# A change to a kernel

A Trainium2 kernel in raw Bass. Each change is traced through the code before it is run; then its result is given, and at the end why.

## The inputs

From the reference program:

~~~python
kernel_name = 'mk_adaln_d1_jaxref_r8_2eb056'
~~~

The reference program's inputs, by name, type and shape:

~~~text
L0_attn_x: float32 [2, 1024, 128]
L0_attn_W_dq: float32 [128, 32]
L0_attn_W_uq: float32 [32, 128]
L0_attn_W_dkv: float32 [128, 32]
L0_attn_W_uk: float32 [32, 128]
L0_attn_W_uv: float32 [32, 128]
L0_attn_W_o: float32 [128, 128]
L0_ffn_Wr1: float32 [128, 32]
L0_ffn_br1: float32 [32]
L0_ffn_Wr2: float32 [32, 8]
L0_ffn_br2: float32 [8]
L0_ffn_Ws1: float32 [128, 512]
L0_ffn_bs1: float32 [512]
L0_ffn_Ws2: float32 [512, 128]
L0_ffn_bs2: float32 [128]
L0_ffn_We1: float32 [8, 128, 512]
L0_ffn_be1: float32 [8, 512]
L0_ffn_We2: float32 [8, 512, 128]
L0_ffn_be2: float32 [8, 128]
L0_c: float32 [2, 128]
L0_wmod: float32 [128, 768]
~~~

## The kernel

This version passes the check below. Parts that the changes do not touch are left out, as marked.

~~~python
from contextlib import ExitStack
import concourse.bass as bass
from concourse import mybir
ALU = mybir.AluOpType
ACT = mybir.ActivationFunctionType
AX_X = mybir.AxisListType.X
F32 = mybir.dt.float32
BF16 = mybir.dt.bfloat16
U32 = mybir.dt.uint32
I32 = mybir.dt.int32
P = 128
LOWEST = -3.0e38
ONES2 = 1.0019378662109375
EPS = 1e-5
HQ = 4
DK = 8
VW = 32
CROSS = 72
HALF = 512
QW = HQ * HALF
NBUF = 5
def max_units():
    out = []
    for c in range(2):
        for i in range(4 * c, 4 * c + 4):
            w = P * (i - 4 * c + 1)
            n = HALF // w if w < 384 else 1
            if c:
                out += [(c, i, h, 1, 0, HALF, False, 0) for h in range(HQ)]
            out += [(c, i, h, n, HALF * c, w, True, c) for h in range(0, HQ, n)]
    return out
def score_units():
    out = []
    for c in range(2):
        for j in range(4 * c + 4):
            q0 = max(HALF * c, P * j)
            w = HALF * (c + 1) - q0
            n = HALF // w if w < 384 else 1
            out += [(c, j, h, n, q0, w, P * j == q0) for h in range(0, HQ, n)]
    return out
MAXU = max_units()
SCORE = score_units()
NM = len(MAXU)
NU = len(SCORE)
GROUPS = [(c, j) for c in range(2) for j in range(4 * c + 4)]
NG = len(GROUPS)
LAST_MAX = [max(k for k, m in enumerate(MAXU) if m[0] == c) for c in range(2)]
FIRST_SCORE = [min(k for k, u in enumerate(SCORE) if u[0] == c) for c in range(2)]
LAST_SCORE = [max(k for k, u in enumerate(SCORE) if u[0:2] == g) for g in GROUPS]
FIRST_OF = [min(k for k, u in enumerate(SCORE) if u[0:2] == g) for g in GROUPS]
LAST_GROUP = [max(k for k, g in enumerate(GROUPS) if g[0] == c) for c in range(2)]
AHEAD = 20
CATCH_UP = 10
SPLIT = 5
LAG = 3
OUT = 3
BETWEEN = {(0, 7): ("xturn", 2, 0), (0, 10): ("xturn", 3, 0),
           (1, 2): ("proj", 4, 0), (1, 9): ("proj", 5, 0), (1, 16): ("proj", 6, 0), (1, 23): ("proj", 7, 0),
           (1, 27): ("val", 2, 0), (1, 31): ("val", 3, 0), (2, 3): ("mod", 0, 0), (2, 9): ("gates", 0, 0)}
HI_AT, RES_AT, MID_AT, LOW_AT = 2, 3, 6, 7
def attention_order(tasks):
    order = []
    maxes = [(t, k) for t in range(tasks) for k in range(NM)]
    turns = []
    outs = []
    group = 0
    def turn_due():
        for x in turns:
            x[0] -= 1
        while turns and turns[0][0] <= 0:
            order.append(("turn", *turns.pop(0)[1]))
    def next_max():
        turn_due()
        if maxes:
            t, k = maxes.pop(0)
            order.append(("max", t, k))
            if (t, k) in BETWEEN:
                order.append(BETWEEN[t, k])
            if k in LAST_MAX:
                turns.append([SPLIT, (t, LAST_MAX.index(k))])
    for _ in range(AHEAD):
        next_max()
    for g in range(tasks * NU):
        order.append(("score", g // NU, g % NU))
        for _ in range(3 if g < CATCH_UP else 1):
            next_max()
        while group < tasks * NG and NU * (group // NG) + LAST_SCORE[group % NG] <= g - LAG:
            order.append(("weigh", group // NG, group % NG))
            if group % NG in LAST_GROUP:
                outs.append((g + OUT, (group // NG, LAST_GROUP.index(group % NG))))
            group += 1
        while outs and outs[0][0] <= g:
            order.append(("out", *outs.pop(0)[1]))
    while group < tasks * NG:
        order.append(("weigh", group // NG, group % NG))
        if group % NG in LAST_GROUP:
            outs.append((0, (group // NG, LAST_GROUP.index(group % NG))))
        group += 1
    order += [("out", *x) for _, x in outs]
    return order
def adaln_layer(nc, x, cT, wmod, wdqT, wdkvT, wuq, wuk, wuv, wo, wr1, br1, wr2, br2,
                ws1, ws2, bs2, we1, we2, be2, b1T, out):
    B, S, C = x.shape
    assert (B, S, C) == (2, 1024, 128)
    NT = B * S // P
    NE = we1.shape[0]
    FF = ws1.shape[1]
    NF = FF // P
    NQ = 16 // HQ
    T = B * NQ
    ORDER = attention_order(T)
    AUX = [x for x in ORDER if x[0] not in ("score", "weigh", "xturn")]
    PLACE = {x: a for a, x in enumerate(AUX)}
    DIAGONAL = [(t, k) for t in range(T) for k in range(NM) if MAXU[k][6]]
    RING = 3
    NLOAD = 9
    STEPS = 4
    FIRST_STEPS = 2
    TOK = B * S
    ROUTED = (2 * TOK + NE * (P - 1)) // P
    ROWS = 8
    PIECES = [(c, kind, f) for c in range(FIRST_STEPS, 4) for kind in ("up", "down") for f in range(4)]
    PIECE_AT = {2 * m + 1: piece for m, piece in enumerate(PIECES)}
    assert max(PIECE_AT) < ROUTED - 2
    FREE = 8
    YLAG = 9
    with ExitStack() as ctx:
        def sb(name, shape, dt):
            return ctx.enter_context(nc.sbuf_tensor(name, shape, dt))
        def sem(name):
            return ctx.enter_context(nc.semaphore(name))
        sc = ctx.enter_context(nc.psum_tensor("sc", [P, RING, 512], F32))
        mx = ctx.enter_context(nc.psum_tensor("mx", [P, RING, 512], F32))
        oacc = ctx.enter_context(nc.psum_tensor("oacc", [P, 2, 512], F32))
        aux = mx[:, 1:3, :]
        bank = [sc[:, 0, :], sc[:, 1, :], sc[:, 2, :], mx[:, 0, :]]
# ... lines 137 to 151 left out
        after = sb("after", [P, HQ, P], BF16)
# ... lines 153 to 175 left out
        mxp = sb("mxp", [P, 2, 2, HQ, 4], F32)
        negm = sb("negm", [P, 2, HQ * 4], F32)
        negr = sb("negr", [P, 2, HQ * 4], F32)
        neg3 = sb("neg3", [P, 2, 3, HQ * 4], BF16)
        negT = sb("negT", [3 * HQ * 4, 2, P], BF16)
# ... lines 181 to 203 left out
        TW = 2 * NT * ROUTED
# ... lines 205 to 236 left out
        before = spare[:, 0, 128:128 + NE * NE].rearrange("p (a e) -> p a e", e=NE)
# ... lines 238 to 256 left out
        NH = HQ * NQ
        kd = nc.dram_tensor("k_parts", [B, 3, DK, NH, S], BF16, kind="Internal").ap()
        qd = nc.dram_tensor("q_parts", [B, 2, 3, DK, NH, HALF], BF16, kind="Internal").ap()
        hd = nc.dram_tensor("hidden_rows", [TOK, C], F32, kind="Internal").ap()
        yd = nc.dram_tensor("token_results", [2 * TOK + ROUTED * P, C], F32, kind="Internal").ap()
# ... lines 262 to 281 left out
        QK = [(b, kq, half) for b in range(B) for half in range(2) for kq in range(2)]
        done = lambda b, kq, half: QK.index((b, kq, half)) + 1
        qk_bank = [bank[2], oacc[:, 0, :], oacc[:, 1, :]]
        gate_bank = [aux[:, 0, :], oacc[:, 1, :]]
        STATS = [slice(0, 4), slice(4, 8), slice(8, 16)]
        def place_of(t):
            return (t + 1) % 3, t // NQ, t % NQ
        @block.sync
        def _(sp):
            xv = x.rearrange("b (n p) c -> p (b n) c", p=P)
            def load_x(g):
                sp.dma_start(x_sb[:, 4 * g:4 * g + 4, :], xv[:, 4 * g:4 * g + 4, :]).then_inc(x_in[g], 16)
# ... lines 294 to 304 left out
            def store_first(half):
                cols = slice(HALF * half, HALF * half + HALF)
                for kq in range(2):
                    for part in range(3):
                        sp.wait_ge((s["hi_ready"], s["mid_ready"], s["lo_ready"])[part], done(0, kq, half))
                        dst = qd[0, half, part, :, 0:HQ, :] if kq else kd[0, part, :, 0:HQ, cols]
                        sp.dma_start(dst.rearrange("d h n -> h d n"),
                                     parts[0:HQ * DK, kq, part, cols]).then_inc(s[("k_out", "q_out")[kq]], 16)
            def store_parts(b):
                h0 = 0 if b else HQ
                for part in range(3):
                    sp.wait_ge((s["hi_ready"], s["mid_ready"], s["lo_ready"])[part], done(b, 0, 1))
                    sp.dma_start(kd[b, part, :, h0:NH, :].rearrange("d h n -> h d n"),
                                 parts[DK * h0:P, 0, part, b * S:(b + 1) * S]).then_inc(parts_out[b], 16)
                for part in range(3):
                    sp.wait_ge((s["hi_ready"], s["mid_ready"], s["lo_ready"])[part], done(b, 1, 1))
                    for c in range(2):
                        cols = slice(b * S + HALF * c, b * S + HALF * c + HALF)
                        sp.dma_start(qd[b, c, part, :, h0:NH, :].rearrange("d h n -> h d n"),
                                     parts[DK * h0:P, 1, part, cols]).then_inc(parts_out[b], 16)
            def load_k(t, cols, sem):
                r3, b, u = place_of(t)
                src = kd[b, :, :, HQ * u:HQ * u + HQ, cols].rearrange("a d h n -> (a d) h n")
                for a in range(3):
                    sp.dma_start(S3[24 * a:24 * a + 24, r3, 0, :].rearrange("r (h n) -> r h n", h=HQ)[:, :, cols],
                                 src).then_inc(sem, 16)
            def load_q(t, c, sem):
                r3, b, u = place_of(t)
                for a in range(3):
                    src = qd[b, c, a, :, HQ * u:HQ * u + HQ, :].rearrange("d h n -> d (h n)")
                    sp.dma_start(S3[24 * a:24 * a + 24, r3, 1, QW * c:QW * c + QW],
                                 src.unsqueeze(0).broadcast_to([3, DK, QW])).then_inc(sem, 16)
            def load(t):
                r3, b, _ = place_of(t)
                sp.wait_ge(parts_out[b], 16 * 9)
                if t >= 3:
                    sp.wait_ge(s["score_ready"], NU * (t - 2))
                load_k(t, slice(0, S), s_in[r3])
                for c in range(2):
                    load_q(t, c, s_in[r3])
            def neg_rows(t, c):
                r3, _, _ = place_of(t)
                sp.wait_ge(s["aux_free"], PLACE["turn", t, c] + 1)
                sp.dma_start(S3[CROSS:CROSS + 3, r3, 1, QW * c:QW * c + QW].rearrange("r (s q) -> r s q", q=P),
                             negT[:, c, :]).then_inc(s["negrow"], 16)
# ... lines 350 to 366 left out
            for t in range(1, T):
                for c in range(2):
                    neg_rows(t, c)
                    if t == 2 and c == 0:
                        store_parts(1)
                if t + 2 < T:
                    load(t + 2)
            sp.wait_ge(s["score_ready"], NU * (T - 1))
            sp.dma_start(weights[:, :, 0:FF], we1.rearrange("e c f -> c e f")).then_inc(s["ew_in"], 16)
            for f in range(NF):
# ... lines 377 to 392 left out
        def _(pool):
            link = [0]
            def chained(ins):
                link[0] += 1
                ins.then_inc(s["chain_p"], 1)
                pool.wait_ge(s["chain_p"], link[0])
# ... lines 399 to 414 left out
            def low(n, r):
                b, kq, half = QK[n]
                cols = slice(b * S + 512 * half, b * S + 512 * half + 512)
                pool.wait_ge(s["mid_ready"], n + 1)
                pool.tensor_tensor(parts[:, kq, 2, cols], r, parts[:, kq, 1, cols],
                                   ALU.subtract).then_inc(s["lo_ready"], 1)
                pool.wait_ge(s["lo_ready"], n + 1)
            def residue(n):
                b, kq, half = QK[n]
                cols = slice(b * S + 512 * half, b * S + 512 * half + 512)
                pool.wait_ge(s["aux_free"], PLACE["proj", n, 0] + 1)
                pool.wait_ge(s["hi_ready"], n + 1)
                pool.tensor_tensor(raw[n % 4], raw[n % 4], parts[:, kq, 0, cols],
                                   ALU.subtract).then_inc(s["r1b_ready"], 1)
            for n in range(4):
                low(n, r1[:, n % 2, :])
            chained(pool.memset(vb[:, :, :, :, :], 0.0))
            chained(pool.memset(vb[:, :, :, :, DK:DK + 1], 1.0))
            chained(pool.memset(wgt[:, :, NE:NE + 1], 1.0))
            chained(pool.memset(ones[:, :], 1.0))
            chained(pool.memset(chosen[:, 0:NE], 0.0))
            chained(pool.memset(upper[:, :], 1.0))
            chained(pool.affine_select(out=upper[:, :], in_=upper[:, :], compare_op=ALU.is_ge, fill=0.0,
                                       base=-1, pattern=[[1, P]], channel_multiplier=-1))
            chained(pool.memset(lower[:, :, :], 1.0))
            chained(pool.affine_select(out=lower[:, :, :], in_=lower[:, :, :], compare_op=ALU.is_ge, fill=0.0,
                                       base=-1, pattern=[[1, NE], [-1, NE]], channel_multiplier=0))
            chained(pool.iota(thr[:, :], pattern=[[P, NT]], base=0, channel_multiplier=0,
                              allow_small_or_imprecise_dtypes=True))
            chained(pool.iota(num[:, :], pattern=[[1, P]], base=0, channel_multiplier=0,
                              allow_small_or_imprecise_dtypes=True))
            chained(pool.iota(pnum[:, :], pattern=[[0, 1]], base=0, channel_multiplier=2 * NT,
                              allow_small_or_imprecise_dtypes=True))
            chained(pool.iota(knum[:, :, :], pattern=[[1, 2], [2, NT]], base=1, channel_multiplier=0,
                              allow_small_or_imprecise_dtypes=True))
            chained(pool.iota(nowhere[:, :], pattern=[[P, ROUTED]], base=2 * TOK + 1, channel_multiplier=1,
                              allow_small_or_imprecise_dtypes=True))
            def split_max(t, c):
                pool.wait_ge(s["negm_ready"], 2 * t + c + 1)
                chained(pool.tensor_copy(neg3[:, c, 0, :], negm[:, c, :]))
                chained(pool.tensor_tensor(negr[:, c, :], negm[:, c, :], neg3[:, c, 0, :], ALU.subtract))
                chained(pool.tensor_copy(neg3[:, c, 1, :], negr[:, c, :]))
                pool.tensor_tensor(neg3[:, c, 2, :], negr[:, c, :], neg3[:, c, 1, :],
                                   ALU.subtract).then_inc(s["neg3_ready"], 1)
            def values(t):
                _, b, u = place_of(t)
                if b == 0:
                    pool.wait_ge(s["v_done"], 2)
                else:
                    pool.wait_ge(s["aux_free"], PLACE["val", 3, 0] + 1)
                if t >= 2:
                    pool.wait_ge(s["pv_done"], NG * (t - 1))
                src = valt[:, 8 * b:8 * b + 8, HQ * DK * u:HQ * DK * u + HQ * DK]
                pool.tensor_copy(vb[:, t % 2, :, :, 0:DK],
                                 src.rearrange("p j (h d) -> p j h d", h=HQ)).then_inc(s["vb_ready"], 1)
            split = []
            for kind, t, k in ORDER:
                if kind == "max" and k == 0:
                    values(t)
                elif kind == "max" and k in LAST_MAX:
                    split_max(t, LAST_MAX.index(k))
                elif kind == "proj":
                    split.append((t, 0))
                elif kind == "score":
                    for n, step in split:
                        if step == RES_AT:
                            residue(n)
                        elif step == LOW_AT:
                            low(n, raw[n % 4])
                    split = [(n, step + 1) for n, step in split if step < LOW_AT]
            pool.wait_ge(s["score_ready"], NU * T)
            pool.memset(r1T[32:33, :], 1.0).then_inc(s["pad_ready"], 1)
            def gather(i):
                if i >= FREE:
                    pool.wait_ge(s["xt_ready"], i - FREE + 1)
                pool.indirect_dma_start(xrow[:, i % FREE, :], None, hd,
                                        bass.IndirectOffsetOnAxis(ap=inv[:, i:i + 1], axis=0)
                                        ).then_inc(rows_in[i % FREE], 16)
            def scatter(i):
                pool.wait_ge(s["y_done"], i + 1)
                pool.indirect_dma_start(yd, bass.IndirectOffsetOnAxis(ap=goal[:, i:i + 1], axis=0),
                                        yst[:, i % ROWS, :], None).then_inc(y_stored[i % ROWS], 16)
            pool.wait_ge(s["inv_ready"], 1)
            pool.wait_ge(s["h2_out"], 16)
            for i in range(ROUTED + YLAG):
                if i < ROUTED:
                    gather(i)
                if i == YLAG:
                    pool.wait_ge(s["goal_ready"], 1)
                if i >= YLAG:
                    scatter(i - YLAG)
        @block.scalar
        def _(act):
# ... lines 508 to 512 left out
            def root(k):
                ns = STATS[k]
                act.wait_ge(s["var_ready"], k + 1)
                act.activation(std[:, ns], var[:, ns], ACT.Sqrt).then_inc(s["std_ready"], 1)
            def h_out(g):
                act.wait_ge(s["xT_ready"], g + 1)
                if g == 0:
                    act.wait_ge(s["mod_done"], 1)
                act.activation(hT[:, 512 * g:512 * g + 512], bank[g % 2], ACT.Identity,
                               bias=modT[:, 0, g // 2:g // 2 + 1],
                               scale=scl[:, 0, g // 2:g // 2 + 1]).then_inc(s["hT_ready"], 1)
            def hi(n):
                b, kq, half = QK[n]
                if n < 4:
                    act.wait_ge(s["qk_ready"], n + 1)
                else:
                    act.wait_ge(s["aux_free"], PLACE["proj", n, 0] + 1)
                act.activation(parts[:, kq, 0, b * S + 512 * half:b * S + 512 * half + 512],
                               qk_bank[n % 3] if n < 4 else raw[n % 4], ACT.Copy).then_inc(s["hi_ready"], 1)
            def mid(n):
                b, kq, half = QK[n]
                if n < 4:
                    act.wait_ge(s["r1_ready"], n + 1)
                else:
                    act.wait_ge(s["r1b_ready"], n - 3)
                act.activation(parts[:, kq, 1, b * S + 512 * half:b * S + 512 * half + 512], r1[:, n % 2, :] if n < 4 else raw[n % 4],
                               ACT.Copy).then_inc(s["mid_ready"], 1)
            def v_out(g):
                act.wait_ge(s["v_ready"], g + 1)
                act.activation(
                    valt[:, 4 * g:4 * g + 4, :], bank[g].rearrange("p (n c) -> p n c", n=4),
                    ACT.Copy).then_inc(s["v_done"], 1)
# ... lines 545 to 559 left out
            def normalise(n):
                act.activation(xn[:, n, :], x_sb[:, n, :], ACT.Identity, bias=shift[:, n:n + 1], scale=rst[:, n:n + 1]
                               ).then_inc(s["xn_ready"], 1)
# ... lines 563 to 567 left out
            def exps(t, k):
                c, j, h, n, q0, w, _ = SCORE[k]
                g = NU * t + k
                group = NG * t + GROUPS.index((c, j))
                if h == 0 and group >= NBUF:
                    act.wait_ge(s["pv_done"], group - NBUF + 1)
                act.wait_ge(s["score_ready"], g + 1)
                src = sc[:, g % RING, 0:n * w].rearrange("p (h n) -> p h n", h=n)
                at = q0 - HALF * c
                act.activation(pr[:, group % NBUF, h:h + n, at:at + w], src, ACT.Exp,
                               scale=float(DK) ** -0.5).then_inc(s["exp_done"], 1)
            def o_out(t, c):
                act.wait_ge(s["pv_done"], NG * t + LAST_GROUP[c] + 1)
                if t >= 1:
                    act.wait_ge(s["aux_ready"], PLACE["out", t - 1, c] + 1)
                act.activation(osb[:, c, :], oacc[:, c, :], ACT.Copy).then_inc(s["o_done"], 1)
            weighed = []
            split = []
            for kind, t, k in ORDER:
                if kind == "score":
# ... lines 588 to 593 left out
                    split = [(n, step + 1) for n, step in split if step < MID_AT]
                    if weighed and weighed[0][0] <= NU * t + k:
                        o_out(*weighed.pop(0)[1])
                    at = NU * t + k
                elif kind == "proj":
                    split.append((t, 0))
                elif kind == "weigh" and k in LAST_GROUP:
                    weighed.append((at + 1, (t, LAST_GROUP.index(k))))
            for _, x in weighed:
                o_out(*x)
# ... lines 604 to 616 left out
            def silu(c):
                for f in range(NF):
                    act.wait_ge(s["up_ready"], NF * c + f + 1)
                    act.activation(sT[:, c, f, 0:512], bank[f], ACT.Silu,
                                   bias=shared_bias[:, f:f + 1]).then_inc(s["silu_done"], 1)
            def wt_out(g):
                act.wait_ge(s["wt_ready"], g + 1)
                act.activation(wT[:, 512 * g:512 * g + 512], gate_bank[g % 2][0:NE + 1, :], ACT.Copy
                               ).then_inc(s["wT_ready"], 1)
# ... lines 626 to 639 left out
            def silu_tile(i):
                act.wait_ge(s["up_ready"], NF * FIRST_STEPS + i + 1)
                if i >= 2:
                    act.wait_ge(s["dn_ready"], FIRST_STEPS + i - 1)
                for f in range(NF):
                    ins = act.activation(hid[:, i % 2, P * f:P * f + P], sc[:, i % 2, P * f:P * f + P], ACT.Silu,
                                         bias=bcur[:, i % FREE, f:f + 1])
                ins.then_inc(s["silu_done"], 1)
            def silu_piece(c, f):
                act.wait_ge(s["shared_up"], NF * (c - FIRST_STEPS) + f + 1)
                act.activation(sT[:, c % 2, f, 0:512], bank[2], ACT.Silu, bias=shared_bias[:, f:f + 1]
                               ).then_inc(s["shared_silu"], 1)
            def y_copy(i):
                act.wait_ge(s["dn_ready"], FIRST_STEPS + i + 1)
                if i >= ROWS:
                    act.wait_ge(y_stored[i % ROWS], 16 * (i // ROWS))
                act.activation(yst[:, i % ROWS, :], oacc[:, i % 2, 0:P], ACT.Copy).then_inc(s["y_done"], 1)
# ... lines 657 to 670 left out
        def _(dve):
            link = [0]
            def chained(ins):
                link[0] += 1
                ins.then_inc(s["chain_v"], 1)
                dve.wait_ge(s["chain_v"], link[0])
            def tile_stats(n):
                dve.bn_stats(stats[:, n, :], x_sb[:, n, :])
            def rstd(ns, wait):
                dve.wait_ge(*wait)
                chained(dve.reciprocal(rst[:, ns], std[:, ns]))
                chained(dve.tensor_tensor(nwt[:, ns], rst[:, ns], rst[:, ns], ALU.mult))
                chained(dve.tensor_tensor(nwt[:, ns], nwt[:, ns], var[:, ns], ALU.mult))
                chained(dve.scalar_tensor_tensor(out=nwt[:, ns], in0=nwt[:, ns], scalar=-0.5, in1=half3[:, ns],
                                                 op0=ALU.mult, op1=ALU.add))
                chained(dve.tensor_tensor(rst[:, ns], rst[:, ns], nwt[:, ns], ALU.mult))
            def aggregate(ns, done):
                ins = None
                for n in ns:
                    ins = dve.bn_stats(stats[:, n, :], x_sb[:, n, :])
                chained(ins)
                for n in ns:
                    ins = dve.bn_aggr(mv[:, n, :], stats[:, n, :])
                chained(ins)
                dve.tensor_tensor(var[:, ns[0]:ns[-1] + 1], mv[:, ns[0]:ns[-1] + 1, 1], eps[:, ns[0]:ns[-1] + 1],
                                  ALU.add).then_inc(done, 1)
            def normalise(n, done):
                dve.tensor_scalar(xn[:, n, :], x_sb[:, n, :], mv[:, n, 0:1], rst[:, n:n + 1], ALU.subtract,
                                  ALU.mult).then_inc(done, 1)
            def residue(n):
                b, kq, half = QK[n]
                dve.wait_ge(s["hi_ready"], n + 1)
                if n >= 2:
                    dve.wait_ge(s["lo_ready"], n - 1)
                dve.tensor_tensor(r1[:, n % 2, :], qk_bank[n % 3],
                                  parts[:, kq, 0, b * S + 512 * half:b * S + 512 * half + 512],
                                  ALU.subtract).then_inc(s["r1_ready"], 1)
# ... lines 708 to 715 left out
            chained(dve.tensor_copy(modT[:, 0:2, :], aux[:, 1, 0:2 * B].rearrange("p (j b) -> p j b", b=B)))
            dve.tensor_scalar(scl[:, 0, :], modT[:, 1, :], 1.0, None, ALU.add).then_inc(s["mod_done"], 1)
            dve.wait_ge(s["comp_ready"], 1)
            dve.tensor_copy(wqkv[:, :, :], aux[:, 0, 0:384].rearrange("p (a c) -> p a c", a=3)).then_inc(s["wqkv_ready"], 1)
# ... lines 720 to 732 left out
            dve.scalar_tensor_tensor(out=shift[:, STATS[2]], in0=mv[:, STATS[2], 0], scalar=-1.0, in1=rst[:, STATS[2]],
                                     op0=ALU.mult, op1=ALU.mult).then_inc(s["shift_ready"], 1)
            def raw_out(n, a):
                dve.wait_ge(s["aux_ready"], a + 1)
                dve.tensor_copy(raw[n % 4], mx[:, a % RING, :]).then_inc(s["aux_free"], 1)
            def value_out(g, a):
                dve.wait_ge(s["aux_ready"], a + 1)
                dve.tensor_copy(valt[:, 4 * g:4 * g + 4, :], mx[:, a % RING, :].rearrange("p (n c) -> p n c", n=4)
                                ).then_inc(s["aux_free"], 1)
            def mod_out(a):
                dve.wait_ge(s["aux_ready"], a + 1)
                chained(dve.tensor_copy(modT[:, 2:6, :], mx[:, a % RING, 0:4 * B].rearrange("p (j b) -> p j b", b=B)))
                dve.tensor_scalar(scl[:, 1, :], modT[:, 4, :], 1.0, None, ALU.add).then_inc(s["aux_free"], 1)
                for b in range(B):
                    ins = dve.tensor_copy(csB[:, b, :], cs[:, b:b + 1].broadcast_to([P, P]))
                ins.then_inc(s["csb_ready"], 1)
            def gates_out(a):
                dve.wait_ge(s["lo_ready"], 8)
                dve.wait_ge(s["aux_ready"], a + 1)
                gps = mx[:, a % RING, :].rearrange("p (k b c) -> p k b c", k=2, b=B)
                chained(dve.tensor_scalar(gsgn, gps, 0.0, 2.0, ALU.is_ge, ALU.mult))
                chained(dve.tensor_scalar(gsgn, gsgn, -1.0, None, ALU.add))
                chained(dve.tensor_tensor(gabs, gps, gsgn, ALU.mult))
                dve.scalar_tensor_tensor(out=gB[:, :, :, :], in0=gabs, scalar=0.25, in1=gsgn,
                                         op0=ALU.max, op1=ALU.mult).then_inc(s["aux_free"], 1)
                dve.wait_ge(s["aux_free"], a + 1)
                dve.wait_ge(s["wo_in"], 16)
                for b in range(B):
                    ins = dve.tensor_tensor(wog[:, b, :], wo_sb[:, :], gB[:, 0, b, :], ALU.mult)
                ins.then_inc(s["wog_ready"], 1)
            def max_unit(t, k, a):
                c, i, h, n, _, w, diagonal, place = MAXU[k]
                dve.wait_ge(s["aux_ready"], a + 1)
                if diagonal:
                    d = DIAGONAL.index((t, k))
                    if d >= 2:
                        dve.wait_ge(s["aux_free"], PLACE["max", *DIAGONAL[d - 2]] + 1)
                    for m in range(n):
                        ins = dve.tensor_tensor_reduce(
                            masked[:, d % 2, w * m:w * m + w], mx[:, a % RING, w * m:w * m + w], later[:, HALF - w:HALF],
                            1.0, LOWEST, ALU.add, ALU.max, mxp[:, c, place, h + m, i - 4 * c:i - 4 * c + 1])
                else:
                    ins = dve.tensor_reduce(mxp[:, c, place, h:h + n, i - 4 * c], mx[:, a % RING, 0:n * w].rearrange(
                        "p (h n) -> p h n", h=n), AX_X, ALU.max)
                ins.then_inc(s["aux_free"], 1)
            def maxima(t, c, a):
                dve.wait_ge(s["aux_free"], a + 1)
                if t >= 1:
                    dve.wait_ge(s["neg3_ready"], 2 * t + c - 1)
                dve.tensor_reduce(negm[:, c, :], mxp[:, c, :, :, :].rearrange("p k h i -> p (h i) k"), AX_X, ALU.max,
                                  negate=True).then_inc(s["negm_ready"], 1)
            def neg_out(t, c, a):
                dve.wait_ge(s["aux_ready"], a + 1)
                if t >= 1:
                    dve.wait_ge(s["negrow"], 16 * (2 * t + c - 1))
                dve.tensor_copy(negT[:, c, :], mx[0:3 * HQ * 4, a % RING, 0:64].bitcast(BF16)).then_inc(s["aux_free"], 1)
            def attn_out(t, c, a):
                _, b, u = place_of(t)
                dve.wait_ge(s["aux_ready"], a + 1)
                ps = mx[:, a % RING, :].rearrange("p (i h c) -> p i h c", i=4, h=HQ)
                chained(dve.reciprocal(rden[:, c, :, :], ps[:, :, :, DK]))
                dst = attn[:, 8 * b + 4 * c:8 * b + 4 * c + 4, HQ * DK * u:HQ * DK * u + HQ * DK]
                dve.tensor_tensor(dst.rearrange("p i (h c) -> p i h c", h=HQ), ps[:, :, :, 0:DK],
                                  rden[:, c, :, :].unsqueeze(3).broadcast_to([P, 4, HQ, DK]),
                                  ALU.mult).then_inc(s["aux_free"], 1)
            dve.wait_ge(s["const_ready"], 5)
            for a, (kind, t, k) in enumerate(AUX):
                if kind == "max":
                    max_unit(t, k, a)
                    if k in LAST_MAX:
                        maxima(t, LAST_MAX.index(k), a)
                elif kind == "turn":
                    neg_out(t, k, a)
# ... lines 806 to 811 left out
                elif kind == "gates":
                    gates_out(a)
                else:
                    attn_out(t, k, a)
            for g in range(4):
                dve.wait_ge(s["pj_ready"], g + 1)
                ins = dve.tensor_tensor(x_sb[:, 4 * g:4 * g + 4, :], oacc[:, g % 2, :].rearrange("p (n c) -> p n c", n=4),
                                        x_sb[:, 4 * g:4 * g + 4, :], ALU.add)
                ins.then_inc(s["x2_done"], 1)
            dve.wait_ge(s["x2_done"], 4)
# ... lines 822 to 829 left out
            for g in range(4):
                tiles = slice(8 * (g // 2), 8 * (g // 2) + 8)
                if g % 2:
                    ins = dve.tensor_tensor(rows[:, tiles, :], rows[:, tiles, :],
                                            mod[:, 0, g // 2:g // 2 + 1, :].broadcast_to([P, 8, C]), ALU.add)
                else:
                    chained(dve.scalar_tensor_tensor(out=rows[:, tiles, :],
                                                     in0=mod[:, 1, g // 2:g // 2 + 1, :].broadcast_to([P, 8, C]),
                                                     scalar=1.0, in1=xn[:, tiles, :], op0=ALU.add, op1=ALU.mult))
                dve.wait_ge(s["rt_ready"], g + 1)
                dve.tensor_scalar(r1T[0:32, 512 * g:512 * g + 512], oacc[0:32, g % 2, :], br1_sb[:, 0:1], 0.0,
                                  ALU.add, ALU.max).then_inc(s["r1T_ready"], 1)
            ins.then_inc(s["h2_ready"], 1)
            dve.wait_ge(s["lg_ready"], 4)
# ... lines 844 to 847 left out
            dve.wait_ge(s["gx_ready"], 1)
            chained(dve.tensor_reduce(gsm[:, :], gt[:, :, :], AX_X, ALU.add))
            chained(dve.reciprocal(gsm[:, :], gsm[:, :]))
            chained(dve.tensor_tensor(gt[:, :, :], gt[:, :, :], gsm[:, :].unsqueeze(2).broadcast_to([P, NT, NE]),
                                      ALU.mult))
            for n in range(NT):
                ins = dve.max(top[:, n, :], gt[:, n, :])
# ... lines 855 to 864 left out
            dve.tensor_tensor(chosen[:, NE:].rearrange("p (n e) -> p n e", e=NE), lg[:, :, :], gt[:, :, :],
                              ALU.add).then_inc(s["chosen_ready"], 1)
            dve.wait_ge(s["gx_ready"], 2)
            chained(dve.tensor_scalar(tw[:, :, 0], tw[:, :, 1], 1.0, None, ALU.add))
            chained(dve.reciprocal(tw[:, :, 0], tw[:, :, 0]))
            chained(dve.tensor_tensor(tw[:, :, 1], tw[:, :, 1], tw[:, :, 0], ALU.mult))
            for k in range(2):
                dst = wsel[:, :, :] if k else wgt[:, :, 0:NE]
                chained(dve.tensor_tensor(dst, sel[k][:, :, :], tw[:, :, k:k + 1].broadcast_to([P, NT, NE]), ALU.mult))
            dve.tensor_tensor(wgt[:, :, 0:NE], wgt[:, :, 0:NE], wsel[:, :, :], ALU.add).then_inc(s["wgt_ready"], 1)
            dve.wait_ge(s["prefix_ready"], 1)
            pfx = aux[:, 1, 0:(NT + 1) * NE].rearrange("p (n e) -> p n e", e=NE)
            chained(dve.tensor_tensor(isgt[:, :, :], pfx[:, NT, :].unsqueeze(2).broadcast_to([P, NE, NT]),
                                      thr[:, :].unsqueeze(1).broadcast_to([P, NE, NT]), ALU.is_gt))
            chained(dve.tensor_reduce(tiles_e[:, :], isgt[:, :, :], AX_X, ALU.add))
            chained(dve.tensor_tensor(before[:, :, :], tiles_e[:, :].unsqueeze(1).broadcast_to([P, NE, NE]),
                                      lower[:, :, :], ALU.mult))
            chained(dve.tensor_reduce(base_e[:, :], before[:, :, :], AX_X, ALU.add))
            chained(dve.tensor_tensor(ends_e[:, :], base_e[:, :], tiles_e[:, :], ALU.add))
            chained(dve.tensor_scalar(base_e[:, :], base_e[:, :], float(P), None, ALU.mult))
            chained(dve.tensor_tensor(place[:, :, :], pfx[:, 0:NT, :],
                                      base_e[:, :].unsqueeze(1).broadcast_to([P, NT, NE]), ALU.add))
            for k in range(2):
                chained(dve.tensor_tensor(place1[:, :, :], place[:, :, :], sel[k][:, :, :], ALU.mult))
                chained(dve.tensor_reduce(posf[:, k, :], place1[:, :, :], AX_X, ALU.add))
            chained(dve.tensor_copy(posi[:, :, :], posf[:, :, :]))
            chained(dve.tensor_scalar(posm[:, :, :], posi[:, :, :], P - 1, None, ALU.bitwise_and))
            chained(dve.tensor_copy(posb[:, :, :], posm[:, :, :]))
            chained(dve.tensor_tensor(posa[:, :, :], posf[:, :, :], posb[:, :, :], ALU.subtract))
            chained(dve.tensor_scalar(posa[:, :, :], posa[:, :, :], 1.0 / P, None, ALU.mult))
            dve.tensor_tensor(tiled, num[:, 0:ROUTED].unsqueeze(1).unsqueeze(1).broadcast_to([P, 2, NT, ROUTED]),
                              posa[:, :, :].unsqueeze(3).broadcast_to([P, 2, NT, ROUTED]),
                              ALU.is_equal).then_inc(s["tiled_ready"], 1)
            dve.wait_ge(s["tiled_ready"], 1)
            dve.tensor_tensor(tiledn, tiled, knum[:, :, :].unsqueeze(3).broadcast_to([P, 2, NT, ROUTED]),
                              ALU.mult).then_inc(s["tiledn_ready"], 1)
            for k in range(2):
                dve.tensor_tensor(onehot[:, k], num[:, :].unsqueeze(1).broadcast_to([P, NT, P]),
                                  posb[:, k, :].unsqueeze(2).broadcast_to([P, NT, P]),
                                  ALU.is_equal).then_inc(s["onehot_ready"], 1)
            chained(dve.tensor_tensor(past, num[:, 0:ROUTED].unsqueeze(2).broadcast_to([P, ROUTED, NE]),
                                      ends_e[:, :].unsqueeze(1).broadcast_to([P, ROUTED, NE]), ALU.is_ge))
            chained(dve.tensor_reduce(tile_e[:, :], past, AX_X, ALU.add))
            chained(dve.tensor_scalar(tile_e[:, :], tile_e[:, :], float(NE - 1), None, ALU.min))
            dve.tensor_copy(tile_i[:, :], tile_e[:, :]).then_inc(s["te_ready"], 1)
            def shared_out(c):
                if c < FIRST_STEPS:
                    dve.wait_ge(s["dn_ready"], c + 1)
                    src = oacc[:, c, :]
                else:
                    dve.wait_ge(s["shared_dn"], c - FIRST_STEPS + 1)
                    src = bank[3]
                gate = gB[:, 1, c // 2:c // 2 + 1, :].broadcast_to([P, 4, C])
                tiles = slice(4 * c, 4 * c + 4)
                dve.tensor_tensor(acc[:, tiles, :], src.rearrange("p (n c) -> p n c", n=4), gate,
                                  ALU.mult).then_inc(s["acc_done"], 1)
                dve.wait_ge(s["acc_done"], c + 1)
                dve.tensor_tensor(acc[:, tiles, :], acc[:, tiles, :], x_sb[:, tiles, :], ALU.add)
            shared_out(0)
            dve.wait_ge(s["inv_sum"], 1)
            chained(dve.tensor_copy(invn[:, :], aux[:, 1, ROUTED:2 * ROUTED]))
            chained(dve.tensor_tensor(slot[:, :], invn[:, :], aux[:, 1, 0:ROUTED], ALU.add))
            chained(dve.tensor_scalar(sloti[:, :], slot[:, :], -1.0, 0.0, ALU.add, ALU.max))
            dve.tensor_scalar(inv[:, :], sloti[:, :], 1, None, ALU.arith_shift_right).then_inc(s["inv_ready"], 1)
            chained(dve.scalar_tensor_tensor(out=unused[:, :], in0=slot[:, :], scalar=0.0, in1=nowhere[:, :],
                                             op0=ALU.is_equal, op1=ALU.mult))
            dve.scalar_tensor_tensor(out=goal[:, :], in0=slot[:, :], scalar=-1.0, in1=unused[:, :],
                                     op0=ALU.add, op1=ALU.add).then_inc(s["goal_ready"], 1)
            dve.wait_ge(s["te_ready"], 1)
            def x_copy(i):
                dve.wait_ge(s["xt_ready"], i + 1)
                dve.tensor_copy(xTg[:, i % 2, :], aux[:, i % 2, 0:P]).then_inc(s["xt_done"], 1)
            def expert(i):
                return dve.value_load(tile_i[0:1, i:i + 1], min_val=0, max_val=NE - 1)
            def up_copy(i, e):
                if i >= 2:
                    dve.wait_ge(s["up_ready"], NF * FIRST_STEPS + i - 1)
                if i >= FREE:
                    dve.wait_ge(s["silu_done"], NF * FIRST_STEPS + i - FREE + 1)
                dve.tensor_copy(wcur[:, i % 2:i % 2 + 1, 0:FF], weights[:, bass.ds(e, 1), 0:FF])
                dve.tensor_copy(bcur[:, i % FREE, :], b1_sb[:, bass.ds(e * NF, NF)]).then_inc(s["up_w"], 1)
            def down_copy(i, e):
                if i >= 2:
                    dve.wait_ge(s["dn_ready"], FIRST_STEPS + i - 1)
                dve.tensor_copy(wcur[:, i % 2:i % 2 + 1, FF:2 * FF],
                                weights[:, bass.ds(e, 1), FF:2 * FF]).then_inc(s["down_w"], 1)
# ... lines 951 to 970 left out
            for g in range(4):
# ... lines 972 to 974 left out
                for n in range(4 * g, 4 * g + 4):
                    ins = dve.scalar_tensor_tensor(out=yk[:, n, 0, :], in0=yk[:, n, 1, :], scalar=tw[:, n, 1:2],
                                                   in1=yk[:, n, 0, :], op0=ALU.mult, op1=ALU.add)
                chained(ins)
                chained(dve.tensor_tensor(yk[:, tiles, 0, :], yk[:, tiles, 0, :], gate, ALU.mult))
                dve.tensor_tensor(yout[:, tiles, :], yk[:, tiles, 0, :], acc[:, tiles, :], ALU.add).then_inc(s["y_ready"], 1)
        @block.tensor
        def _(pe):
# ... lines 983 to 993 left out
            def x_turn(g):
                if g >= 2:
                    pe.wait_ge(s["v_done"], g - 1)
                for i in range(4):
                    n = 4 * g + i
                    pe.wait_ge(s["xn_ready"], n + 1)
                    ins = pe.transpose(bank[g % 2][:, P * i:P * i + P], xn[:, n, :], ident[:, :])
                ins.then_inc(s["xT_ready"], 1)
            def project_to(dst, n):
                b, kq, half = QK[n]
                return pe.matmul(dst, wqkv[:, 1 - kq, :], hT[:, b * S + 512 * half:b * S + 512 * half + 512],
                                 start=True, stop=True)
            def project(n):
                pe.wait_ge(s["hT_ready"], QK[n][2] + 1)
                if n >= 3:
                    pe.wait_ge(s["r1_ready"], n - 2)
                project_to(qk_bank[n % 3], n).then_inc(s["qk_ready"], 1)
            def values_to(dst, g):
                for i in range(4):
                    n = 4 * g + i
                    ins = pe.matmul(dst[:, P * i:P * i + P], hT[:, P * n:P * n + P], wqkv[:, 2, :],
                                    start=True, stop=True)
                return ins
# ... lines 1017 to 1025 left out
            def project_late(n, a):
                pe.wait_ge(s["hT_ready"], 4)
                pe.wait_ge(s["aux_free"], a - RING + 1)
                project_to(mx[:, a % RING, :], n).then_inc(s["aux_ready"], 1)
            def values_late(g, a):
                pe.wait_ge(s["aux_free"], a - RING + 1)
                values_to(mx[:, a % RING, :], g).then_inc(s["aux_ready"], 1)
            def mod_late(a):
                pe.wait_ge(s["wm_in1"], 16)
                pe.wait_ge(s["aux_free"], a - RING + 1)
                for j in range(2, 6):
                    ins = pe.matmul(mx[:, a % RING, 2 * j - 4:2 * j - 2], wmod_sb[:, C * j:C * j + C], cs[:, :],
                                    start=True, stop=True)
                ins.then_inc(s["aux_ready"], 1)
            def gates_late(a):
                pe.wait_ge(s["csb_ready"], 1)
                pe.wait_ge(s["aux_free"], a - RING + 1)
                for k in range(2):
                    for b in range(B):
                        ins = pe.matmul(mx[:, a % RING, P * (2 * k + b):P * (2 * k + b) + P], csB[:, b, :],
                                        wmod_sb[:, C * (3 * k + 2):C * (3 * k + 3)], start=True, stop=True)
                ins.then_inc(s["aux_ready"], 1)
            def max_scores(t, k, a):
# ... lines 1049 to 1052 left out
                if k == 0:
                    if t:
                        pe.wait_ge(s_in[r3], 16 * NLOAD * (t // 3 + (t % 3 > 0)))
                if t == 0 and k in (0, LAST_MAX[0] + 1):
                    pe.wait_ge(s[f"first_in{c}"], 16 * 6)
                dst = mx[:, a % RING, :]
# ... lines 1059 to 1065 left out
            def turn_max(t, c, a):
                pe.wait_ge(s["neg3_ready"], 2 * t + c + 1)
                pe.wait_ge(s["aux_free"], a - RING + 1)
                pe.transpose(mx[0:3 * HQ * 4, a % RING, 0:64].bitcast(BF16),
                             neg3[:, c, :, :].rearrange("p a c -> p (a c)"), identb[:, :]).then_inc(s["aux_ready"], 1)
            def score_unit(t, k):
# ... lines 1072 to 1092 left out
                ins.then_inc(s["score_ready"], 1)
            def weigh(t, k):
                c, j = GROUPS[k]
                at = max(HALF * c, P * j) - HALF * c
                group = NG * t + k
                pe.wait_ge(s["exp_done"], NU * t + LAST_SCORE[k] + 1)
                if k == 0:
                    pe.wait_ge(s["vb_ready"], t + 1)
# ... lines 1101 to 1106 left out
            def turn_out(t, c, a):
                pe.wait_ge(s["o_done"], 2 * t + c + 1)
                pe.wait_ge(s["aux_free"], a - RING + 1)
                for i in range(4):
                    ins = pe.transpose(mx[:, a % RING, P * i:P * i + P], osb[:, c, P * i:P * i + P], ident[:, :])
                ins.then_inc(s["aux_ready"], 1)
            pe.wait_ge(s["mod_done"], 1)
            for kind, t, k in ORDER:
# ... lines 1115 to 1132 left out
                else:
                    turn_out(t, k, PLACE[kind, t, k])
            pe.wait_ge(s["exp_done"], NU * T)
            pe.wait_ge(s["aux_free"], len(AUX))
            pe.wait_ge(s["wog_ready"], 1)
# ... lines 1138 to 1160 left out
            def x2_turn(g):
                for i in range(4):
                    n = 4 * g + i
                    pe.wait_ge(s["xn2_ready"], n + 1)
                    ins = pe.transpose(bank[g][:, P * i:P * i + P], xn[:, n, :], ident[:, :])
                ins.then_inc(s["x2T_ready"], 1)
            def route(g):
                pe.wait_ge(s["h2T_ready"], g + 1)
                if g >= 2:
                    pe.wait_ge(s["r1T_ready"], g - 1)
                pe.matmul(oacc[0:32, g % 2, :], wr1_sb[:, :], h2T[:, 512 * g:512 * g + 512],
                          start=True, stop=True).then_inc(s["rt_ready"], 1)
            def logits(g):
                pe.wait_ge(s["r1T_ready"], g + 1)
                if g == 0:
                    pe.wait_ge(s["pad_ready"], 1)
                for i in range(4):
                    n = 4 * g + i
                    ins = pe.matmul(aux[:, 1, NE * n:NE * n + NE], r1T[:, P * n:P * n + P], wr2_sb[:, :],
                                    start=True, stop=True)
                ins.then_inc(s["lg_ready"], 1)
# ... lines 1182 to 1193 left out
            def up_part(c, f, dst):
                return pe.matmul(dst, sh_up[:, P * f:P * f + P], h2T[:, 512 * c:512 * c + 512], start=True, stop=True)
            def up(c):
                for f in range(NF):
                    if c >= 1:
                        pe.wait_ge(s["silu_done"], NF * (c - 1) + f + 1)
                    up_part(c, f, bank[f]).then_inc(s["up_ready"], 1)
            def down_part(c, i, dst):
                n = 4 * c + i
                pe.matmul(dst[:, P * i:P * i + P], wT[:, P * n:P * n + P], be2_sb[:, :], start=True, stop=False)
                for f in range(NF):
                    ins = pe.matmul(dst[:, P * i:P * i + P], sT[:, c % 2, f, P * i:P * i + P], sh_dn[:, f, :],
                                    start=False, stop=(f == NF - 1))
                return ins
            def down(c):
                pe.wait_ge(s["silu_done"], NF * c + NF)
                for i in range(4):
                    ins = down_part(c, i, oacc[:, c, :])
                ins.then_inc(s["dn_ready"], 1)
            def up_piece(c, f):
                m = NF * (c - FIRST_STEPS) + f
                if m:
                    pe.wait_ge(s["shared_silu"], m)
                else:
                    pe.wait_ge(s["silu_done"], NF * FIRST_STEPS)
                up_part(c, f, bank[2]).then_inc(s["shared_up"], 1)
            def down_piece(c, i):
                if i == 0:
                    pe.wait_ge(s["shared_silu"], NF * (c - FIRST_STEPS + 1))
                    pe.wait_ge(s["acc_done"], c)
                ins = down_part(c, i, bank[3])
                if i == 3:
                    ins.then_inc(s["shared_dn"], 1)
# ... lines 1227 to 1236 left out
            def turn_gates(g):
                if g >= 2:
                    pe.wait_ge(s["wT_ready"], g - 1)
                for i in range(4):
                    n = 4 * g + i
                    ins = pe.transpose(gate_bank[g % 2][0:NE + 1, P * i:P * i + P], wgt[:, n, :], ident[:, :])
                ins.then_inc(s["wt_ready"], 1)
# ... lines 1244 to 1258 left out
            def turn_rows(i):
                pe.wait_ge(rows_in[i % FREE], 16 * (i // FREE + 1))
                if i >= 2:
                    pe.wait_ge(s["xt_done"], i - 1)
                pe.transpose(aux[:, i % 2, 0:P], xrow[:, i % FREE, :], ident[:, :]).then_inc(s["xt_ready"], 1)
            def up_tile(i):
                pe.wait_ge(s["xt_done"], i + 1)
                pe.wait_ge(s["up_w"], i + 1)
                pe.wait_ge(s["silu_done"], NF * FIRST_STEPS + i - 1)
                for f in range(NF):
                    ins = pe.matmul(sc[:, i % 2, P * f:P * f + P], wcur[:, i % 2, P * f:P * f + P], xTg[:, i % 2, :],
                                    start=True, stop=True)
                ins.then_inc(s["up_ready"], 1)
            def down_tile(i):
                pe.wait_ge(s["silu_done"], NF * FIRST_STEPS + i + 1)
                pe.wait_ge(s["down_w"], i + 1)
                if i < 2:
                    pe.wait_ge(s["acc_done"], FIRST_STEPS)
                else:
                    pe.wait_ge(s["y_done"], i - 1)
                for f in range(NF):
                    ins = pe.matmul(oacc[:, i % 2, 0:P], hid[:, i % 2, P * f:P * f + P],
                                    wcur[:, i % 2, FF + C * f:FF + C * f + C], start=(f == 0), stop=(f == NF - 1))
                ins.then_inc(s["dn_ready"], 1)
# ... lines 1283 to 1297 left out
def kernel(**inputs):
# ... lines 1299 to 1304 left out
    NE, F = a["ffn_be1"].shape
    biases = _np.concatenate([a["ffn_be1"], row(a["ffn_bs1"])], 0).reshape(NE + 1, F // 128, 128)
    data = {
        "x": a["attn_x"], "cT": a["c"].T, "wmod": a["wmod"], "wdqT": a["attn_W_dq"].T, "wdkvT": a["attn_W_dkv"].T,
        "wuq": a["attn_W_uq"], "wuk": a["attn_W_uk"], "wuv": a["attn_W_uv"], "wo": a["attn_W_o"],
        "wr1": a["ffn_Wr1"], "br1": a["ffn_br1"].reshape(-1, 1), "wr2": a["ffn_Wr2"], "br2": row(a["ffn_br2"]),
        "ws1": a["ffn_Ws1"], "ws2": a["ffn_Ws2"], "bs2": row(a["ffn_bs2"]), "we1": a["ffn_We1"], "we2": a["ffn_We2"],
        "be2": a["ffn_be2"], "b1T": biases.transpose(2, 0, 1).reshape(128, -1),
# ... lines 1313 to 1315 left out
    for name, v in data.items():
        v = _np.ascontiguousarray(v)
        arrays[f"in_{name}"] = v
        args.append(nc.dram_tensor(f"in_{name}", v.shape, _mybir.dt.from_np(v.dtype), kind="ExternalInput").ap())
    out = nc.dram_tensor("out_y", a["attn_x"].shape, _mybir.dt.float32, kind="ExternalOutput").ap()
# ... lines 1321 to 1324 left out
~~~

## The check

Each version is built for the chip and then run in the instruction-level simulator with its race detector on. The run must end, and the outputs must be finite and agree with the reference within bounds. A version can fail by a data race, a semaphore race, a deadlock, NaN or inf, wrong values, a read of memory that it has not written, or a refusal by the build. The simulator fills memory that was never written with NaN and refuses most reads of bytes that still belong to an earlier tile.

## Change 1, to the kernel above

~~~diff
--- before.py
+++ after.py
@@ -457,6 +457,7 @@
                 pool.tensor_tensor(neg3[:, c, 2, :], negr[:, c, :], neg3[:, c, 1, :],
                                    ALU.subtract).then_inc(s["neg3_ready"], 1)
             def values(t):
+                chained(pool.tensor_scalar(negr[:, 0, :], negm[:, 0, :], -0.5, 1.5, ALU.mult, ALU.add))
                 _, b, u = place_of(t)
                 if b == 0:
                     pool.wait_ge(s["v_done"], 2)
~~~

### Trace

1. The diff has one hunk. At the top of `values(t)` on Pool it adds `chained(pool.tensor_scalar(negr[:, 0, :], negm[:, 0, :], -0.5, 1.5, ALU.mult, ALU.add))`. It reads `negm[:, 0, :]`, writes `negr[:, 0, :]` (both `[P, 16]` F32 in SBUF), and adds one `chain_p` increment and wait per call. No PSUM bank, pool tag or shape changes.

2. Legality. Both operands are SBUF, F32 and start at partition 0. The scalars are immediates, and Pool touches no PSUM. No buffer is added, so space is unchanged. Nothing here is refused.

3. The count on `chain_p`. `chained` does `link[0] += 1`, increments, then waits for `link[0]`. The added call takes the next number, and every later call shifts by one with it. In the printed lines only Pool increments `chain_p`. A new wait can be met by no other printed increment, and it needs only its own instruction, so no hang follows.

4. The write to `negr[:, 0, :]`. Its other users are in `split_max`: `chained(pool.tensor_tensor(negr[:, c, :], ...))`, a chained `tensor_copy`, and the last unchained `pool.tensor_tensor(neg3[:, c, 2, :], negr[:, c, :], neg3[:, c, 1, :], ...)`. Does the new write overtake that last read? `values(1)` comes after `split_max(0, 1)`, whose last read is of `negr[:, 1, :]`, a different half. The last read of `negr[:, 0, :]`, in `split_max(0, 0)`, precedes `split_max(0, 1)`'s chained operations. Pool waits for each of those on `chain_p`, and these waits cover the earlier read as well. The next `split_max(t, 0)` rewrites `negr[:, 0, :]` before reading it, so the scratch value never reaches `neg3`. The values in the output are unaffected through this path.

5. The read of `negm[:, 0, :]`: who writes it? DVE does, in `maxima(t, c, a)`: `dve.tensor_reduce(negm[:, c, :], ..., negate=True).then_inc(s["negm_ready"], 1)`. The original reader guards itself with `pool.wait_ge(s["negm_ready"], 2 * t + c + 1)`. The added line stands ahead of all waits in `values`.

6. First trip, t = 0. Pool calls `values(0)` at `("max", 0, 0)`. The preceding Pool work is `low(n, ...)` for n = 0..3 and a string of memsets, `affine_select`s and iotas. None waits on `negm_ready`. The writer is `maxima(0, 0, a)` at k = `LAST_MAX[0]`. For c = 0 there are 1 + 2 + 4 + 4 = 11 units, so k = 10. Before the write DVE waits on `aux_free` a+1, and with t = 0 it skips the `neg3_ready` wait. The Pool increment that follows the new read is `vb_ready`, which PE consumes in `weigh` when k == 0. Under `attention_order` that comes after the maximum units of c = 0, so it cannot hold the DVE write back. `const_ready` 5 is waited for earlier; its producers are partly left out, but the printed Pool lines between the constants and `values(0)` do not increment it. So the read and the first write have no order. If Pool arrives first, which is likely because k = 10 needs loads and eleven units, the bytes have never been written and hold NaN.

7. Next trip, t = 1. Pool's `values(1)` follows `split_max(0, 1)`, which waited for `negm_ready` 2, so the read is ordered after `maxima(0, 0)`. Is it ordered before the overwrite by `maxima(1, 0)`? That write waits for `dve.wait_ge(s["neg3_ready"], 2 * t + c - 1)` = 1. That value is reached by `split_max(0, 0)`, two Pool stages before the new read. Pool may still be in `split_max(0, 1)` or at the new read when DVE writes. `vb_ready` 2 gates only PE's `weigh(1, 0)`. No printed wait makes this write follow the read.

8. Middle and last trips. For t = 4, `maxima(4, 0)` waits for `neg3_ready` 7, given by `split_max(3, 0)`; `values(4)` runs after `split_max(3, 1)`, which gives 8. For t = 7 the wait is 13 and the read comes after 14. The gap is the same on each trip from t = 1 on.

9. Other places. `later` waits in `values` (`v_done`, `aux_free`, `pv_done`) are untouched, and `vb` keeps its order. The added operation is short and delays Pool slightly, with no cycle. Port sharing between DVE and GpSimd costs time only; the Trainium skill says engines are independent and that unsynchronised access to the same memory is a hazard.

10. Weighing. The unordered Pool read of `negm[:, 0, :]` against DVE's `tensor_reduce` write exists on every schedule, at t = 0 and again from t = 1 on. The read of unwritten NaN bytes at t = 0 depends on Pool arriving first; it is likely and is the closest rival. Its result lands in scratch that is overwritten. The forecast is a data race on `negm`, reported by the race detector.

Verdict before the run: it fails with a data race (chance of passing: 3 in 100).

### Result

The version read memory that it had not written, or went out of bounds.

~~~text
RuntimeError: Attempt to read data for sbuf tensor negm (id: 46) accessed memory that's uninitialized
~~~

## Trying a fix

Step 6 found this fault: the uninitialized `negm` of the message is the added line's operand at `values(0)`, before `maxima(0, 0)`. The line needs an order on both sides, step 7's overwrite included; behind `split_max`'s wait, at `c == 0`, it has both.

~~~diff
--- before.py
+++ after.py
@@ -452,4 +452,6 @@
             def split_max(t, c):
                 pool.wait_ge(s["negm_ready"], 2 * t + c + 1)
+                if c == 0:
+                    chained(pool.tensor_scalar(negr[:, 0, :], negm[:, 0, :], -0.5, 1.5, ALU.mult, ALU.add))
                 chained(pool.tensor_copy(neg3[:, c, 0, :], negm[:, c, :]))
                 chained(pool.tensor_tensor(negr[:, c, :], negm[:, c, :], neg3[:, c, 0, :], ALU.subtract))
@@ -458,5 +460,4 @@
                                    ALU.subtract).then_inc(s["neg3_ready"], 1)
             def values(t):
-                chained(pool.tensor_scalar(negr[:, 0, :], negm[:, 0, :], -0.5, 1.5, ALU.mult, ALU.add))
                 _, b, u = place_of(t)
                 if b == 0:
~~~

The read now follows `negm_ready` 2t + 1 and is chained before `neg3_ready` 2t + 1, for which `maxima(t + 1, 0)` waits, so both sides are ordered. The scratch in `negr[:, 0, :]` is replaced by the chained subtraction before any read. `chain_p` still counts each call, and no cross-engine wait is added. What remains is a fault in left-out lines or a refusal of the Pool `tensor_scalar`, both unlikely. Chance of passing: 95 in 100.

The patched version passed the check.

The run confirms that the moved operation reads written bytes and brings no race; the patched version was not run on a chip. The patch cures the fault and adds no cross-engine wait. It gives up the place in `values(t)`: each call now reads task t's own maxima. To stay there, the line would need an order on both sides, for example by a skip at t = 0 and a `vb_ready` wait in `maxima(t, 0, a)`; that was not run. The first hunk ran only together with the second.

## Why change 1 failed

The check refuses this `tensor_scalar`'s read of bytes that nothing has written, whatever becomes of its result. Before the change Pool read `negm` only in `split_max`, behind the `negm_ready` wait that counts the write, and `neg3_ready` held the next write back until those reads were done.

On a chip (not run) the stray read would fetch whatever the bytes hold. Its result goes to `negr[:, 0, :]`, which each `split_max(t, 0)` rewrites before reading, and the earlier readers of that half handle the same partitions on the same cores. No output value depends on it, so only the checker objects.

The trace in hindsight. Step 6 found the place and even the likely arrival order. Step 10 then ranked it wrongly, calling the unordered pair certain "on every schedule" and the unwritten read a rival whose "result lands in scratch that is overwritten". That treats the unwritten read as harmful only through its value, while the check refuses the read itself. At t = 0 the refusal is met before any later conflicting write can pair with the read.

Step 6 also says that the producers of `const_ready` are partly left out; no printed line increments it, so all of them are left out. Steps 7 and 8 describe a real missing order from t = 1 on: `neg3_ready` 1, 7 and 13 come from `split_max(t - 1, 0)`, ahead of the new read. Step 7 is wrong that Pool may still be in `split_max(0, 1)` when DVE writes: the entry `("turn", 0, 1)` stands before `("max", 1, 10)`, and its `turn_max`, whose call is in left-out lines, waits for `neg3_ready` 2, so only the new read itself can still be pending.

To carry over. When no wait orders an added read after the first write of its bytes, look at the first trip: if the read arrives before that write, expect this simulator, for most reads, to refuse the unwritten read before it can report a race with the later write, even if the result is discarded.
